# A change to a kernel

A Trainium2 kernel in Tile for eight cores. Each change is traced through the code before it is run; then its result is given, and at the end why.

## The reference

~~~python
import numpy as np
import jax
import jax.numpy as jnp
def _softmax(x, axis=-1):
    return jax.nn.softmax(x, axis=axis)
def _gelu(x):
    return jax.nn.gelu(x, approximate=True)
def _silu(x):
    return jax.nn.silu(x)
def _sigmoid(x):
    return jax.nn.sigmoid(x)
def _layernorm(x, axis=-1, eps=1e-5):
    m = jnp.mean(x, axis=axis, keepdims=True)
    v = jnp.var(x, axis=axis, keepdims=True)
    return (x - m) / jnp.sqrt(v + eps)
def _scatter_add(tgt, idx, src, axis=0):
    return tgt.at[idx].add(src)
def _segment_sum(src, seg, n):
    return jax.ops.segment_sum(src, seg, n)
kernel_name = 'mk_adj_preln_d2_adj_512_5e125e'
def setup_float32(seed: int = 0):
    np.random.seed(seed)
    _w = jnp.asarray
    def _rec_inputs():
        import jax
        import jax.numpy as jnp
        _gk = jax.random.key(0)
        x = 7.22e-05 + 1 * jax.random.normal(jax.random.fold_in(_gk, 1), (128, 128, 512), jnp.float32)
        _w = (1.0 + jnp.arange(128, dtype=jnp.float32)) ** -0.5
        _w = _w / _w.mean()
        _pij = jnp.clip(0.125 * _w[:, None] * _w[None, :], 0.0, 1.0)
        _a = jax.random.uniform(jax.random.fold_in(_gk, 2), (128, 128, 128)) < _pij
        _a = jnp.logical_or(_a, jnp.swapaxes(_a, -1, -2))
        _a = jnp.logical_or(_a, jnp.eye(128, dtype=bool))
        _af = _a.astype(jnp.float32)
        _af = _af * jax.random.uniform(jax.random.fold_in(_gk, 3), (128, 128, 128), jnp.float32, 0.05, 1)
        adj = _af
        return x, adj
    x, adj = _rec_inputs()
    def _L0_gnn_setup():
        import jax, jax.numpy as jnp
        import numpy as np
        EPS_LN = 1e-05
        def hypergraph_conv(x, adj, W, b):
            N, C, _ = adj.shape
            H = (adj != 0).astype(x.dtype)
            w = adj.reshape(N, -1)[:, :C]
            xw = jnp.einsum('ncd,hd->nch', x, W)
            Dn = jnp.einsum('nce,ne->nc', H, w)
            Dn = jnp.where(Dn > 0, 1.0 / Dn, 0.0)
            Be = H.sum(axis=1)
            Be = jnp.where(Be > 0, 1.0 / Be, 0.0)
            m = Be[:, :, None] * jnp.einsum('nce,nch->neh', H, xw)
            out = Dn[:, :, None] * jnp.einsum('nce,neh->nch', H, m)
            return out + b
        def layer_norm(x, g, b):
            mu = jnp.mean(x, axis=-1, keepdims=True)
            var = jnp.var(x, axis=-1, keepdims=True)
            return (x - mu) * jax.lax.rsqrt(var + EPS_LN) * g + b
        key = jax.random.key(0)
        ks = jax.random.split(key, 4)
        N, C, Din, Dh, Dout = (16, 1024, 512, 1024, 512)
        x = jax.random.normal(ks[0], (N, C, Din), dtype=jnp.float32)
        adj = jax.random.uniform(ks[1], (N, C, C), dtype=jnp.float32, minval=0.1, maxval=1.0)
        W1 = jax.random.normal(ks[2], (Dh, Din), dtype=jnp.float32) * (1.0 / np.sqrt(Din))
        b1 = jnp.zeros((Dh,), dtype=jnp.float32)
        gamma = jnp.ones((Dh,), dtype=jnp.float32)
        beta = jnp.zeros((Dh,), dtype=jnp.float32)
        W2 = jax.random.normal(ks[3], (Dout, Dh), dtype=jnp.float32) * (1.0 / np.sqrt(Dh))
        b2 = jnp.zeros((Dout,), dtype=jnp.float32)
        return {'x': x, 'adj': adj, 'W1': W1, 'b1': b1, 'gamma': gamma, 'beta': beta, 'W2': W2, 'b2': b2}
    _L0_gnn_all = _L0_gnn_setup()
    _L0_gnn_in = {k: v for k, v in _L0_gnn_all.items() if k in ('W1', 'b1', 'gamma', 'beta', 'W2', 'b2', )}
    del _L0_gnn_all
    def _L1_gnn_setup():
        import jax, jax.numpy as jnp
        import numpy as np
        EPS = 1e-06
        key = jax.random.key(0)
        k1, k2, k3 = jax.random.split(key, 3)
        B, N, F, O = (8, 4096, 512, 512)
        x = jax.random.normal(k1, (B, N, F), dtype=jnp.float32)
        adj = jax.random.uniform(k2, (B, N, N), dtype=jnp.float32)
        W = jax.random.normal(k3, (O, 2 * F), dtype=jnp.float32) * (1.0 / np.sqrt(2 * F))
        return {'x': x, 'adj': adj, 'W': W}
    _L1_gnn_all = _L1_gnn_setup()
    _L1_gnn_in = {k: v for k, v in _L1_gnn_all.items() if k in ('W', )}
    del _L1_gnn_all
    return {
        "x": x,
        "adj": adj,
        "L0_gnn_W1": _L0_gnn_in["W1"],
        "L0_gnn_b1": _L0_gnn_in["b1"],
        "L0_gnn_gamma": _L0_gnn_in["gamma"],
        "L0_gnn_beta": _L0_gnn_in["beta"],
        "L0_gnn_W2": _L0_gnn_in["W2"],
        "L0_gnn_b2": _L0_gnn_in["b2"],
        "L1_gnn_W": _L1_gnn_in["W"],
    }
def reference_float32(x, adj, L0_gnn_W1, L0_gnn_b1, L0_gnn_gamma, L0_gnn_beta, L0_gnn_W2, L0_gnn_b2, L1_gnn_W):
    import jax
    import jax.numpy as jnp
    def _L0_gnn_ref(x, adj, W1, b1, gamma, beta, W2, b2):
        import jax, jax.numpy as jnp
        import numpy as np
        EPS_LN = 1e-05
        def hypergraph_conv(x, adj, W, b):
            N, C, _ = adj.shape
            H = (adj != 0).astype(x.dtype)
            w = adj.reshape(N, -1)[:, :C]
            xw = jnp.einsum('ncd,hd->nch', x, W)
            Dn = jnp.einsum('nce,ne->nc', H, w)
            Dn = jnp.where(Dn > 0, 1.0 / Dn, 0.0)
            Be = H.sum(axis=1)
            Be = jnp.where(Be > 0, 1.0 / Be, 0.0)
            m = Be[:, :, None] * jnp.einsum('nce,nch->neh', H, xw)
            out = Dn[:, :, None] * jnp.einsum('nce,neh->nch', H, m)
            return out + b
        def layer_norm(x, g, b):
            mu = jnp.mean(x, axis=-1, keepdims=True)
            var = jnp.var(x, axis=-1, keepdims=True)
            return (x - mu) * jax.lax.rsqrt(var + EPS_LN) * g + b
        h = jax.nn.relu(hypergraph_conv(x, adj, W1, b1))
        h = layer_norm(h, gamma, beta)
        y = hypergraph_conv(h, adj, W2, b2)
        return y + x
    def _L1_gnn_ref(x, adj, W):
        import jax, jax.numpy as jnp
        import numpy as np
        EPS = 1e-06
        deg = jnp.sum(adj, axis=-1, keepdims=True)
        agg = jnp.einsum('bij,bjf->bif', adj, x) / jnp.maximum(deg, EPS)
        cat = jnp.concatenate([x, agg], axis=2)
        out = jnp.einsum('bnf,of->bno', cat, W)
        return jax.nn.relu(out)
    h = jnp.maximum(_layernorm(x, axis=-1), 0.0)
    x = x + _L0_gnn_ref(h, adj, L0_gnn_W1, L0_gnn_b1, L0_gnn_gamma, L0_gnn_beta, L0_gnn_W2, L0_gnn_b2)
    h = jnp.maximum(_layernorm(x, axis=-1), 0.0)
    x = x + _L1_gnn_ref(h, adj, L1_gnn_W)
    return x
def setup_inputs():
    return {k: jnp.asarray(v).astype(jnp.bfloat16) for k, v in setup_float32(0).items()}
def reference(**inputs):
    out = reference_float32(**{k: v.astype(jnp.float32) for k, v in inputs.items()})
    return jax.tree.map(lambda v: v.astype(jnp.bfloat16), out)
~~~

## The kernel

This version passes the check below.

~~~python
from contextlib import ExitStack
import concourse.bass as bass
from concourse import mybir
from concourse.libnrt import get_dma_mask_from_physical, logical_to_physical_core_id
from concourse.masks import make_identity
BF = mybir.dt.bfloat16
F32 = mybir.dt.float32
ALU = mybir.AluOpType
ACTF = mybir.ActivationFunctionType
AX = mybir.AxisListType
ENG = mybir.EngineType
P = 128
NB = 16
NP = NB // 2
D = 512
DH = 1024
KD = D // P
KH = DH // P
NARMS = 256
ND = 13
def input_shard_spec():
    return {
        "x": (("core_a", "core_b", "hbm"), None, None),
        "adj": (("core_a", "core_b", "hbm"), None, None),
    }
def kernel(tc, ins, outs):
    with ExitStack() as es:
        _kernel(tc, ins, outs, es)
def _kernel(tc, ins, outs, es):
    nc = tc.nc
    x, adj = ins["x"], ins["adj"]
    W1, b1 = ins["L0_gnn_W1"], ins["L0_gnn_b1"]
    gamma, beta = ins["L0_gnn_gamma"], ins["L0_gnn_beta"]
    W2, b2, W = ins["L0_gnn_W2"], ins["L0_gnn_b2"], ins["L1_gnn_W"]
    out = outs[0]
    def pool(name, bufs, space=None):
        kw = {} if space is None else {"space": space}
        return es.enter_context(tc.tile_pool(name=name, bufs=bufs, **kw))
    PS = bass.MemoryType.PSUM
    const = pool("const", 1)
    landp = pool("land", 1)
    dramp = pool("landd", 1, bass.MemoryType.DRAM)
    sp_ = pool("setup", 1)
    gp = pool("gp", 3)
    bp = pool("bp", 4)
    sm = pool("small", 4)
    pab = pool("pab", 2, PS)
    pc = pool("pc", 1, PS)
    pst = pool("pst", 1, PS)
    pye = pool("pye", 2, PS)
    pd = pool("pd", 2, PS)
    land_s = landp.tile([P, NB - ND, 7, D], BF, name="land_s")
    land_d = dramp.tile([ND, 7, P, D], BF, name="land_d")
    bw2_d = dramp.tile([KD, P], F32, name="bw2_d")
    chunks = [(0, 2), (2, 2), (4, 4), (8, 8)]
    chunk_of = {b: ci for ci, (s, n) in enumerate(chunks) for b in range(s, s + n)}
    xs, adjs, wbs = [], [], []
    for ci, (s, n) in enumerate(chunks):
        xs.append(sp_.tile([P, n, D], BF, name=f"x{ci}"))
        adjs.append(sp_.tile([P, n, P], BF, name=f"adj{ci}"))
        wbs.append(sp_.tile([P, n, P], BF, name=f"wb{ci}"))
    def load_adj(ci, eng):
        s, n = chunks[ci]
        eng.dma_start(out=adjs[ci][:], in_=adj[s:s + n, :, :].rearrange("n c e -> c n e"))
    def load_wb(ci, eng):
        s, n = chunks[ci]
        eng.dma_start(out=wbs[ci][:], in_=adj[s:s + n, 0, :].partition_broadcast(P))
    def load_x(ci, eng):
        s, n = chunks[ci]
        eng.dma_start(out=xs[ci][:], in_=x[s:s + n, :, :].rearrange("n c d -> c n d"))
    w1t = const.tile([P, KD, DH], BF, name="w1t")
    w2t = const.tile([P, KH, D], BF, name="w2t")
    wt = const.tile([P, KH, D], BF, name="wt")
    vec = const.tile([24, P], BF, name="vec")
    b2b = const.tile([P, D], BF, name="b2b")
    load_adj(0, nc.sync)
    load_wb(0, nc.scalar)
    load_x(0, nc.sync)
    nc.sync.dma_start_transpose(out=w1t[:], in_=W1[:, :])
    nc.gpsimd.dma_start(out=vec[0:8, :], in_=b1[:].rearrange("(k p) -> k p", p=P))
    nc.gpsimd.dma_start(out=vec[8:16, :], in_=gamma[:].rearrange("(k p) -> k p", p=P))
    nc.gpsimd.dma_start(out=vec[16:24, :], in_=beta[:].rearrange("(k p) -> k p", p=P))
    load_adj(1, nc.sync)
    load_wb(1, nc.sync)
    load_x(1, nc.sync)
    nc.sync.dma_start_transpose(out=w2t[:], in_=W2[:, :])
    load_adj(2, nc.sync)
    load_wb(2, nc.sync)
    load_x(2, nc.sync)
    nc.sync.dma_start(out=b2b[:], in_=b2[:].partition_broadcast(P))
    load_adj(3, nc.sync)
    load_wb(3, nc.sync)
    ident = const.tile([P, P], BF, name="ident")
    make_identity(nc, ident[:])
    eps = const.tile([P, 1], F32, name="eps")
    nc.vector.memset(eps[:], 1e-5)
    ones = const.tile([P, P], BF, name="ones")
    nc.vector.memset(ones[:], 1.0)
    warm = const.tile([P, 1], F32, name="warm")
    nc.scalar.activation(warm[:], eps[:], ACTF.Sqrt)
    vcol = const.tile([P, 24], F32, name="vcol")
    gcol = const.tile([P, KH], BF, name="gcol")
    bcol = const.tile([P, KH], BF, name="bcol")
    gb = const.tile([P, KH, P], BF, name="gb")
    w2c = const.tile([P, KH, D], BF, name="w2c")
    wmean = const.tile([P, D], F32, name="wmean")
    bw2c = const.tile([P, KD], F32, name="bw2c")
    bw2 = const.tile([P, D], F32, name="bw2")
    def prep_vec():
        vps = pd.tile([P, 24], BF, tag="d", name="vps")
        nc.tensor.transpose(vps[:], vec[:], ident[0:24, 0:24])
        nc.vector.tensor_copy(vcol[:], vps[:])
        nc.vector.tensor_scalar(out=gcol[:], in0=vcol[:, 8:16], scalar1=1.0 / DH, scalar2=None, op0=ALU.mult)
        nc.vector.tensor_copy(bcol[:], vcol[:, 16:24])
        nc.vector.tensor_copy(gb[:], gcol[:].unsqueeze(2).to_broadcast([P, KH, P]))
    def prep_w2():
        mps = pc.tile([P, D], F32, tag="c", name="mps")
        for k in range(KH):
            nc.tensor.matmul(mps[:], lhsT=gb[:, k, :], rhs=w2t[:, k, :], start=(k == 0), stop=(k == KH - 1))
        nc.scalar.copy(wmean[:], mps[:])
        bps = pst.tile([P, KD], F32, tag="s", name="bps")
        for o in range(KD):
            for k in range(KH):
                nc.tensor.matmul(bps[:, o:o + 1], lhsT=w2t[:, k, o * P:(o + 1) * P], rhs=bcol[:, k:k + 1],
                                 start=(k == 0), stop=(k == KH - 1))
        nc.scalar.copy(bw2c[:], bps[:])
        nc.sync.dma_start(out=bw2_d[:, :].rearrange("o p -> p o"), in_=bw2c[:])
        nc.sync.dma_start(out=bw2[:], in_=bw2_d[:, :].rearrange("o p -> (o p)").partition_broadcast(P))
        for k in range(KH):
            if k > 4:
                w2g = gp.tile([P, D], BF, tag="w2g", name="w2g", bufs=2)
                nc.scalar.activation(w2g[:], w2t[:, k, :], ACTF.Copy, scale=vcol[:, 8 + k:9 + k])
                nc.gpsimd.tensor_tensor(out=w2c[:, k, :], in0=w2g[:], in1=wmean[:], op=ALU.subtract)
                continue
            nc.vector.scalar_tensor_tensor(out=w2c[:, k, :], in0=w2t[:, k, :], scalar=vcol[:, 8 + k:9 + k], in1=wmean[:],
                                           op0=ALU.mult, op1=ALU.subtract)
    st = {}
    def setup_h(ci):
        s, n = chunks[ci]
        at, wb = adjs[ci], wbs[ci]
        T = lambda nm: sp_.tile([P, n, P], BF, name=f"{nm}{ci}")
        H, HT, HDT = T("H"), T("HT"), T("HDT")
        nc.vector.tensor_scalar(out=H[:], in0=at[:], scalar1=0.0, scalar2=None, op0=ALU.not_equal)
        (nc.gpsimd if ci == 3 else nc.vector).tensor_tensor(out=wb[:], in0=H[:], in1=wb[:], op=ALU.mult)
        if ci < 2:
            hps = pd.tile([P, n, P], BF, tag="d", name="hps")
            for b in range(n):
                nc.tensor.transpose(hps[:, b, :], H[:, b, :], ident[:])
            nc.scalar.copy(HT[:], hps[:])
        else:
            nc.sync.dma_start_transpose(out=HT[:], in_=H[:].rearrange("p n e -> p (n e)"))
        dn = sp_.tile([P, n], F32, name=f"dn{ci}")
        nc.vector.tensor_reduce(out=dn[:], in_=wb[:], axis=AX.X, op=ALU.add)
        dpos = sp_.tile([P, n], F32, name=f"dpos{ci}")
        nc.vector.tensor_scalar(out=dpos[:], in0=dn[:], scalar1=0.0, scalar2=None, op0=ALU.is_gt)
        nc.vector.tensor_scalar(out=dn[:], in0=dn[:], scalar1=1e-30, scalar2=None, op0=ALU.max)
        nc.vector.reciprocal(dn[:], dn[:])
        nc.vector.tensor_tensor(out=dn[:], in0=dn[:], in1=dpos[:], op=ALU.mult)
        if ci < 3:
            for b in range(n):
                nc.vector.tensor_scalar(out=wb[:, b, :], in0=H[:, b, :], scalar1=dn[:, b:b + 1], scalar2=None, op0=ALU.mult)
        else:
            nc.gpsimd.tensor_tensor(out=wb[:], in0=H[:], in1=dn[:].unsqueeze(2).to_broadcast([P, n, P]), op=ALU.mult)
        st["h", ci] = H
        st["c", ci] = (HT, HDT)
    def setup_be(ci):
        s, n = chunks[ci]
        H = st["h", ci]
        bps = pst.tile([P, n], F32, tag="s", name="beps")
        for b in range(n):
            nc.tensor.matmul(bps[:, b:b + 1], lhsT=H[:, b, :], rhs=ones[:, 0:1], start=True, stop=True)
        be = sp_.tile([P, n], F32, name=f"be{ci}")
        bpos = sp_.tile([P, n], F32, name=f"bpos{ci}")
        nc.vector.tensor_scalar(out=bpos[:], in0=bps[:], scalar1=0.0, scalar2=None, op0=ALU.is_gt)
        nc.vector.tensor_scalar(out=be[:], in0=bps[:], scalar1=1.0, scalar2=None, op0=ALU.max)
        nc.vector.reciprocal(be[:], be[:])
        nc.vector.tensor_tensor(out=be[:], in0=be[:], in1=bpos[:], op=ALU.mult)
        st["be", ci] = be
    def setup_hd(ci):
        s, n = chunks[ci]
        HT, HDT = st["c", ci]
        wb, be = wbs[ci], st["be", ci]
        if ci < 2:
            dps = pd.tile([P, n, P], BF, tag="d", name="hdps")
            for b in range(n):
                nc.tensor.transpose(dps[:, b, :], wb[:, b, :], ident[:])
            src = dps
        else:
            nc.sync.dma_start_transpose(out=HDT[:], in_=wb[:].rearrange("p n e -> p (n e)"))
            src = HDT
        if ci < 3:
            for b in range(n):
                nc.vector.tensor_scalar(out=HDT[:, b, :], in0=src[:, b, :], scalar1=be[:, b:b + 1], scalar2=None, op0=ALU.mult)
        else:
            nc.gpsimd.tensor_tensor(out=HDT[:], in0=HDT[:], in1=be[:].unsqueeze(2).to_broadcast([P, n, P]), op=ALU.mult)
    def setup_an(ci):
        s, n = chunks[ci]
        at = adjs[ci]
        dg = sp_.tile([P, n], F32, name=f"dg{ci}")
        nc.vector.tensor_reduce(out=dg[:], in_=at[:], axis=AX.X, op=ALU.add)
        nc.vector.tensor_scalar(out=dg[:], in0=dg[:], scalar1=1e-6, scalar2=None, op0=ALU.max)
        nc.vector.reciprocal(dg[:], dg[:])
        if ci < 2:
            for b in range(n):
                nc.vector.tensor_scalar(out=at[:, b, :], in0=at[:, b, :], scalar1=dg[:, b:b + 1], scalar2=None, op0=ALU.mult)
        else:
            nc.gpsimd.tensor_tensor(out=at[:], in0=at[:], in1=dg[:].unsqueeze(2).to_broadcast([P, n, P]), op=ALU.mult)
        anT = sp_.tile([P, n, P], BF, name=f"anT{ci}")
        if ci < 2:
            nps = pd.tile([P, n, P], BF, tag="d", name="nps")
            for b in range(n):
                nc.tensor.transpose(nps[:, b, :], at[:, b, :], ident[:])
            nc.scalar.copy(anT[:], nps[:])
        else:
            nc.sync.dma_start_transpose(out=anT[:], in_=at[:].rearrange("p n e -> p (n e)"))
        st["an", ci] = anT
    def ln_small(mv, n, tag):
        sd = sm.tile([P, n], F32, tag=f"sd{tag}", name="sd")
        nc.scalar.activation(sd[:], mv[:, :, 1], ACTF.Sqrt, bias=eps[:])
        rs = sm.tile([P, n], F32, tag=f"rs{tag}", name="rs")
        nc.vector.reciprocal(rs[:], sd[:])
        nm = sm.tile([P, n], F32, tag=f"nm{tag}", name="nm")
        nc.vector.scalar_tensor_tensor(out=nm[:], in0=mv[:, :, 0], scalar=-1.0, in1=rs[:], op0=ALU.mult, op1=ALU.mult)
        return rs, nm
    def ln1(p):
        ci = chunk_of[2 * p]
        o = 2 * p - chunks[ci][0]
        xt = xs[ci]
        mv = sm.tile([P, 2, 2], F32, tag="mv1", name="mv1")
        for b in range(2):
            bs = sm.tile([P, 6], F32, tag="bs1", name="bs1")
            nc.vector.bn_stats(out=bs[:], in_=xt[:, o + b, :])
            nc.vector.bn_aggr(out=mv[:, b, :], in_=bs[:])
        rs, nm = ln_small(mv, 2, "a")
        h = gp.tile([P, 2, D], BF, tag="h", name="h", bufs=5)
        for b in range(2):
            nc.scalar.activation(h[:, b, :], xt[:, o + b, :], ACTF.Relu, bias=nm[:, b:b + 1], scale=rs[:, b:b + 1])
        st["h", p, 0] = h
    def resid(p):
        ci = chunk_of[2 * p]
        o = 2 * p - chunks[ci][0]
        xt, h = xs[ci], st["h", p, 0]
        t = gp.tile([P, 2, D], BF, tag="t", name="t", bufs=3)
        for b in range(2):
            nc.gpsimd.tensor_tensor(out=t[:, b, :], in0=xt[:, o + b, :], in1=b2b[:], op=ALU.add)
            nc.gpsimd.tensor_tensor(out=t[:, b, :], in0=t[:, b, :], in1=h[:, b, :], op=ALU.add)
        st["t", p] = t
    def stage_g(p):
        ci = chunk_of[2 * p]
        o = 2 * p - chunks[ci][0]
        HT, HDT = st["c", ci]
        aps = pst.tile([P, 2, P], F32, tag="s", name="aps")
        for b in range(2):
            nc.tensor.matmul(aps[:, b, :], lhsT=HT[:, o + b, :], rhs=HDT[:, o + b, :], start=True, stop=True)
        AT = gp.tile([P, 2, P], BF, tag="AT", name="AT", bufs=5)
        nc.scalar.copy(AT[:], aps[:])
        st["AT", p] = AT
    def stage_a(p):
        h, AT = st["h", p, 0], st["AT", p]
        aht = gp.tile([P, KD, 2 * P], BF, tag="aht", name="aht")
        for k2 in range(KD // 2):
            ps = pd.tile([P, 2, 2, P], F32, tag="d", name="psa")
            for kk in range(2):
                k = 2 * k2 + kk
                for b in range(2):
                    nc.tensor.matmul(ps[:, kk, b, :], lhsT=h[:, b, k * P:(k + 1) * P], rhs=AT[:, b, :], start=True, stop=True)
            (nc.scalar.copy if k2 else nc.vector.tensor_copy)(aht[:, 2 * k2:2 * k2 + 2, :], ps[:].rearrange("p k b c -> p k (b c)"))
        st["aht", p] = aht
    def stage_b(p, half):
        aht = st["aht", p]
        if half == 0:
            st["r", p] = gp.tile([P, 2, KH, 2 * P], BF, tag="r", name="r")
        r = st["r", p]
        for m2 in range(half * KH // 4, (half + 1) * KH // 4):
            ps = pab.tile([P, 2, 2 * P], F32, tag="ab", name="psb")
            for mm in range(2):
                m = 2 * m2 + mm
                for k in range(KD):
                    nc.tensor.matmul(ps[:, mm, :], lhsT=w1t[:, k, m * P:(m + 1) * P], rhs=aht[:, k, :], start=(k == 0), stop=(k == KD - 1))
            for mm in range(2):
                m = 2 * m2 + mm
                nc.scalar.activation(r[:, 0, m, :], ps[:, mm, :], ACTF.Relu, bias=vcol[:, m:m + 1])
    def tree(p, half):
        r = st["r", p]
        s0, s1, s2 = half * 4, half * 4 + 2, half * 4 + 4
        nc.vector.tensor_tensor(out=r[:, 1, s0:s2, :], in0=r[:, 0, s0:s2, :], in1=r[:, 0, s0:s2, :], op=ALU.mult)
        t2 = gp.tile([P, 2, 2, 2 * P], BF, tag="t2", name="t2", bufs=2)
        nc.vector.tensor_tensor(out=t2[:], in0=r[:, :, s0:s1, :], in1=r[:, :, s1:s2, :], op=ALU.add)
        th = gp.tile([P, 2, 2 * P], BF, tag=f"th{half}", name="th", bufs=2)
        nc.vector.tensor_tensor(out=th[:], in0=t2[:, :, 0, :], in1=t2[:, :, 1, :], op=ALU.add)
        st["th", p, half] = th
        if half == 1:
            t1 = gp.tile([P, 2, 2 * P], BF, tag="t1", name="t1", bufs=2)
            (nc.gpsimd if p else nc.vector).tensor_tensor(out=t1[:], in0=st["th", p, 0][:], in1=th[:], op=ALU.add)
            st["t1", p] = t1
    def stats(p):
        t1 = st["t1", p]
        sps = pst.tile([P, 2, 2], F32, tag="s", name="sps")
        for j in range(2):
            for b in range(2):
                nc.tensor.matmul(sps[:, j, b:b + 1], lhsT=t1[:, j, b * P:(b + 1) * P], rhs=ones[:, 0:1], start=True, stop=True)
        m = sm.tile([P, 2, 2], F32, tag="m", name="m")
        nc.vector.tensor_scalar(out=m[:], in0=sps[:], scalar1=1.0 / DH, scalar2=None, op0=ALU.mult)
        v = sm.tile([P, 2], F32, tag="v", name="v")
        nc.vector.tensor_tensor(out=v[:], in0=m[:, 0, :], in1=m[:, 0, :], op=ALU.mult)
        nc.vector.tensor_tensor(out=v[:], in0=m[:, 1, :], in1=v[:], op=ALU.subtract)
        nc.vector.tensor_scalar(out=v[:], in0=v[:], scalar1=0.0, scalar2=None, op0=ALU.max)
        sd = sm.tile([P, 2], F32, tag="sdc", name="sdc")
        nc.scalar.activation(sd[:], v[:], ACTF.Sqrt, bias=eps[:])
        rs = sm.tile([P, 2], F32, tag="rsc", name="rsc")
        nc.vector.reciprocal(rs[:], sd[:])
        st["rs", p] = rs
    def stage_c(i):
        p, b = divmod(i, 2)
        r = st["r", p]
        cps = pc.tile([P, D], F32, tag="c", name="cps")
        for k in range(KH):
            nc.tensor.matmul(cps[:], lhsT=r[:, 0, k, b * P:(b + 1) * P], rhs=w2c[:, k, :], start=(k == 0), stop=(k == KH - 1))
        rs = st["rs", p]
        xw = bp.tile([P, D], BF, tag="xw", name="xw")
        nc.vector.scalar_tensor_tensor(out=xw[:], in0=cps[:], scalar=rs[:, b:b + 1], in1=bw2[:], op0=ALU.mult, op1=ALU.add)
        st["xw", i] = xw
    def stage_y(i):
        p, b = divmod(i, 2)
        AT, t, xw = st["AT", p], st["t", p], st["xw", i]
        yps = pye.tile([P, D], F32, tag="ye", name="yps")
        nc.tensor.matmul(yps[:], lhsT=AT[:, b, :], rhs=xw[:], start=True, stop=True)
        x1 = bp.tile([P, D], F32, tag="x1", name="x1")
        nc.vector.tensor_tensor(out=x1[:], in0=yps[:], in1=t[:, b, :], op=ALU.add)
        bs = sm.tile([P, 6], F32, tag="bs2", name="bs2")
        nc.vector.bn_stats(out=bs[:], in_=x1[:])
        mv = sm.tile([P, 1, 2], F32, tag="mv2", name="mv2")
        nc.vector.bn_aggr(out=mv[:, 0, :], in_=bs[:])
        rs, nm = ln_small(mv, 1, "b")
        h2 = bp.tile([P, D], BF, tag="h2", name="h2")
        nc.scalar.activation(h2[:], x1[:], ACTF.Relu, bias=nm[:], scale=rs[:])
        st["x1", i], st["h2", i] = x1, h2
    def stage_d(i):
        ci = chunk_of[i]
        o = i - chunks[ci][0]
        anT = st["an", ci]
        h2 = st["h2", i]
        cat = bp.tile([P, KD, 2, P], BF, tag="cat", name="cat")
        for k2 in range(KD // 2):
            dps = pd.tile([P, 2, 2, P], F32, tag="d", name="dps")
            for kk in range(2):
                k = 2 * k2 + kk
                nc.tensor.matmul(dps[:, kk, 0, :], lhsT=h2[:, k * P:(k + 1) * P], rhs=ident[:], start=True, stop=True)
                nc.tensor.matmul(dps[:, kk, 1, :], lhsT=h2[:, k * P:(k + 1) * P], rhs=anT[:, o, :], start=True, stop=True)
            nc.scalar.copy(cat[:, 2 * k2:2 * k2 + 2, :, :], dps[:])
        st["cat", i] = cat
    def stage_e(i):
        cat, x1 = st["cat", i], st["x1", i]
        late = i >= NB - 2
        ops = (pab if late else pye).tile([P, D], F32, tag="ab" if late else "ye", name="ops")
        j = 0
        for k in range(KD):
            for half in range(2):
                nc.tensor.matmul(ops[:], lhsT=cat[:, k, half, :], rhs=wt[:, half * KD + k, :], start=(j == 0), stop=(j == KH - 1))
                j += 1
        ob = bp.tile([P, D], BF, tag="ob", name="ob", bufs=10)
        nc.vector.scalar_tensor_tensor(out=ob[:], in0=ops[:], scalar=0.0, in1=x1[:], op0=ALU.max, op1=ALU.add)
        send(i, ob, coll["cc"])
    out_r = out[:, :, :].rearrange("(r n) c d -> n r c d", r=8)
    def send(n, ob, cc):
        for arm in tc.SwitchCoreId([ENG.Pool, ENG.SP], n=NARMS):
            lg = arm.logical
            rank = lg % 8
            phys = lambda r: logical_to_physical_core_id(lg - rank + r, arm.node_id_4, trn_type="TRN2")
            root = phys(0)
            if rank == 0:
                if n == 0:
                    cc.wait_entry_barrier(synchronizes=[])
                total = sum(bin(get_dma_mask_from_physical(phys(r), root)).count("1") for r in range(1, 8))
                nc.sync.dma_start(out=out[n, :, :], in_=ob[:])
                if n < ND:
                    src, dst = land_d[n, :, :, :], out_r[n, 1:8, :, :]
                else:
                    src, dst = land_s[:, n - ND, :, :], out_r[n, 1:8, :, :].rearrange("r c d -> c r d")
                cc.wait_inc(cc.sems[n], total, acquire=[src])
                nc.sync.dma_start(out=dst, in_=src)
            else:
                dst = land_d[n, rank - 1, :, :] if n < ND else land_s[:, n - ND, rank - 1, :]
                cc.remote_dma(dst, ob[:], remote_sem=cc.sems[n], pid=root % 8, routing_id=arm.pa.rid,
                              dma_engine_mask=get_dma_mask_from_physical(phys(rank), root))
    coll = {}
    def open_cc():
        coll["cc"] = es.enter_context(tc.collective(replica_groups=[list(range(8))], shared_outs=[land_d[:], land_s[:]], sems=NB))
    with tc.manual_schedule(engines={ENG.PE}):
        setup_h(0)
        setup_be(0)
        setup_hd(0)
        ln1(0)
        stage_g(0)
        prep_vec()
        stage_a(0)
        stage_b(0, 0)
        setup_h(1)
        setup_be(1)
        stage_b(0, 1)
        setup_hd(1)
        ln1(1)
        prep_w2()
        stage_g(1)
        stage_a(1)
        resid(0)
        tree(0, 0)
        tree(0, 1)
        stage_b(1, 0)
        stats(0)
        setup_h(2)
        setup_be(2)
        setup_hd(2)
        nc.sync.dma_start_transpose(out=wt[:], in_=W[:, :])
        load_x(3, nc.sync)
        ln1(2)
        stage_b(1, 1)
        for i in range(NB):
            p, b = divmod(i, 2)
            q = p + 2
            if i == 0:
                stage_g(2)
                stage_c(0)
                stage_a(2)
            else:
                if b == 0 and q < NP:
                    stage_a(q)
                stage_c(i)
            if b == 1 and p + 1 < NP:
                stats(p + 1)
            if i >= 2:
                stage_e(i - 2)
            elif q < NP:
                stage_b(q, b)
            if b == 1 and q + 1 < NP:
                stage_g(q + 1)
            stage_y(i)
            if i == 0:
                setup_an(0)
                tree(1, 0)
                tree(1, 1)
            elif i == 1:
                tree(2, 0)
                tree(2, 1)
                setup_an(1)
            elif b == 1 and q < NP:
                tree(q, 0)
            elif b == 0 and p > 1 and q - 1 < NP:
                tree(q - 1, 1)
            if i >= 1:
                stage_d(i - 1)
            if i >= 2 and q < NP:
                stage_b(q, b)
            if b == 0 and q + 1 < NP:
                ln1(q + 1)
            if b == 0 and p + 1 < NP:
                resid(p + 1)
            if i == 0:
                setup_h(3)
                setup_an(2)
            if i == 1:
                setup_be(3)
                setup_hd(3)
                setup_an(3)
                open_cc()
        stage_e(NB - 2)
        stage_d(NB - 1)
        stage_e(NB - 1)
~~~

## The check

Each version is built for the chip and then run in the instruction-level simulator with its race detector on. The run must end, and the outputs must be finite and agree with the reference within bounds. A version can fail by a data race, a semaphore race, a deadlock, NaN or inf, wrong values, a read of memory that it has not written, or a refusal by the build. The simulator fills memory that was never written with NaN and refuses most reads of bytes that still belong to an earlier tile. Tile gives a tile its slot at its first write; tiles of one tag take their slots in the order in which the code first writes them, while other ready work may be reordered; a deadlock over slots is found when the kernel is built.

## Change 1, to the kernel above

~~~diff
--- before.py
+++ after.py
@@ -51,7 +51,6 @@
     pd = pool("pd", 2, PS)
     land_s = landp.tile([P, NB - ND, 7, D], BF, name="land_s")
     land_d = dramp.tile([ND, 7, P, D], BF, name="land_d")
-    bw2_d = dramp.tile([KD, P], F32, name="bw2_d")
     chunks = [(0, 2), (2, 2), (4, 4), (8, 8)]
     chunk_of = {b: ci for ci, (s, n) in enumerate(chunks) for b in range(s, s + n)}
     xs, adjs, wbs = [], [], []
@@ -73,75 +72,79 @@
     wt = const.tile([P, KH, D], BF, name="wt")
     vec = const.tile([24, P], BF, name="vec")
     b2b = const.tile([P, D], BF, name="b2b")
-    load_adj(0, nc.sync)
-    load_wb(0, nc.scalar)
-    load_x(0, nc.sync)
-    nc.sync.dma_start_transpose(out=w1t[:], in_=W1[:, :])
-    nc.gpsimd.dma_start(out=vec[0:8, :], in_=b1[:].rearrange("(k p) -> k p", p=P))
-    nc.gpsimd.dma_start(out=vec[8:16, :], in_=gamma[:].rearrange("(k p) -> k p", p=P))
-    nc.gpsimd.dma_start(out=vec[16:24, :], in_=beta[:].rearrange("(k p) -> k p", p=P))
-    load_adj(1, nc.sync)
-    load_wb(1, nc.sync)
-    load_x(1, nc.sync)
-    nc.sync.dma_start_transpose(out=w2t[:], in_=W2[:, :])
-    load_adj(2, nc.sync)
-    load_wb(2, nc.sync)
-    load_x(2, nc.sync)
-    nc.sync.dma_start(out=b2b[:], in_=b2[:].partition_broadcast(P))
-    load_adj(3, nc.sync)
-    load_wb(3, nc.sync)
     ident = const.tile([P, P], BF, name="ident")
-    make_identity(nc, ident[:])
     eps = const.tile([P, 1], F32, name="eps")
-    nc.vector.memset(eps[:], 1e-5)
     ones = const.tile([P, P], BF, name="ones")
-    nc.vector.memset(ones[:], 1.0)
     warm = const.tile([P, 1], F32, name="warm")
-    nc.scalar.activation(warm[:], eps[:], ACTF.Sqrt)
+    def begin():
+        load_adj(0, nc.sync)
+        load_wb(0, nc.scalar)
+        load_x(0, nc.sync)
+        nc.sync.dma_start(out=vec[0:8, :], in_=b1[:].rearrange("(k p) -> k p", p=P))
+        nc.scalar.dma_start(out=vec[8:16, :], in_=gamma[:].rearrange("(k p) -> k p", p=P))
+        nc.sync.dma_start_transpose(out=w1t[:], in_=W1[:, :])
+        make_identity(nc, ident[:])
+        nc.gpsimd.dma_start(out=vec[16:24, :], in_=beta[:].rearrange("(k p) -> k p", p=P))
+        load_adj(1, nc.sync)
+        load_wb(1, nc.sync)
+        load_x(1, nc.sync)
+        nc.sync.dma_start(out=b2b[:], in_=b2[:].partition_broadcast(P))
+        nc.sync.dma_start_transpose(out=w2t[:], in_=W2[:, :])
+        load_adj(2, nc.sync)
+        load_wb(2, nc.sync)
+        load_x(2, nc.sync)
+        nc.vector.memset(eps[:], 1e-5)
+        nc.vector.memset(ones[:], 1.0)
+        nc.scalar.activation(warm[:], eps[:], ACTF.Sqrt)
     vcol = const.tile([P, 24], F32, name="vcol")
-    gcol = const.tile([P, KH], BF, name="gcol")
-    bcol = const.tile([P, KH], BF, name="bcol")
-    gb = const.tile([P, KH, P], BF, name="gb")
+    gbcol = const.tile([P, KH, 2], BF, name="gbcol")
+    wdiag = const.tile([P, 2, KD, P], BF, name="wdiag")
     w2c = const.tile([P, KH, D], BF, name="w2c")
     wmean = const.tile([P, D], F32, name="wmean")
-    bw2c = const.tile([P, KD], F32, name="bw2c")
+    wsum = const.tile([P, 2, KD], F32, name="wsum")
     bw2 = const.tile([P, D], F32, name="bw2")
     def prep_vec():
         vps = pd.tile([P, 24], BF, tag="d", name="vps")
         nc.tensor.transpose(vps[:], vec[:], ident[0:24, 0:24])
         nc.vector.tensor_copy(vcol[:], vps[:])
-        nc.vector.tensor_scalar(out=gcol[:], in0=vcol[:, 8:16], scalar1=1.0 / DH, scalar2=None, op0=ALU.mult)
-        nc.vector.tensor_copy(bcol[:], vcol[:, 16:24])
-        nc.vector.tensor_copy(gb[:], gcol[:].unsqueeze(2).to_broadcast([P, KH, P]))
-    def prep_w2():
-        mps = pc.tile([P, D], F32, tag="c", name="mps")
-        for k in range(KH):
-            nc.tensor.matmul(mps[:], lhsT=gb[:, k, :], rhs=w2t[:, k, :], start=(k == 0), stop=(k == KH - 1))
-        nc.scalar.copy(wmean[:], mps[:])
-        bps = pst.tile([P, KD], F32, tag="s", name="bps")
+        nc.vector.tensor_scalar(out=gbcol[:, :, 0], in0=vcol[:, 8:16], scalar1=1.0 / DH, scalar2=None, op0=ALU.mult)
+        nc.vector.tensor_copy(gbcol[:, :, 1], vcol[:, 16:24])
+    def prep_sums():
+        bps = pst.tile([P, KD, 2], F32, tag="s", name="bps")
         for o in range(KD):
             for k in range(KH):
-                nc.tensor.matmul(bps[:, o:o + 1], lhsT=w2t[:, k, o * P:(o + 1) * P], rhs=bcol[:, k:k + 1],
+                nc.tensor.matmul(bps[:, o, :], lhsT=w2t[:, k, o * P:(o + 1) * P], rhs=gbcol[:, k, :],
                                  start=(k == 0), stop=(k == KH - 1))
-        nc.scalar.copy(bw2c[:], bps[:])
-        nc.sync.dma_start(out=bw2_d[:, :].rearrange("o p -> p o"), in_=bw2c[:])
-        nc.sync.dma_start(out=bw2[:], in_=bw2_d[:, :].rearrange("o p -> (o p)").partition_broadcast(P))
-        for k in range(KH):
-            if k > 4:
-                w2g = gp.tile([P, D], BF, tag="w2g", name="w2g", bufs=2)
-                nc.scalar.activation(w2g[:], w2t[:, k, :], ACTF.Copy, scale=vcol[:, 8 + k:9 + k])
-                nc.gpsimd.tensor_tensor(out=w2c[:, k, :], in0=w2g[:], in1=wmean[:], op=ALU.subtract)
-                continue
-            nc.vector.scalar_tensor_tensor(out=w2c[:, k, :], in0=w2t[:, k, :], scalar=vcol[:, 8 + k:9 + k], in1=wmean[:],
-                                           op0=ALU.mult, op1=ALU.subtract)
+        nc.vector.tensor_copy(wsum[:], bps[:].rearrange("p o j -> p j o"))
+        for j in range(2):
+            for o in range(KD):
+                nc.vector.tensor_scalar(out=wdiag[:, j, o, :], in0=ident[:], scalar1=wsum[:, j, o:o + 1], scalar2=None, op0=ALU.mult)
+    def prep_rows():
+        mps = pc.tile([P, D], F32, tag="c", name="mps")
+        nc.tensor.matmul(mps[:], lhsT=ones[:], rhs=wdiag[:, 0, :, :], start=True, stop=True)
+        b2ps = pye.tile([P, D], F32, tag="ye", name="b2ps")
+        nc.tensor.matmul(b2ps[:], lhsT=ones[:], rhs=wdiag[:, 1, :, :], start=True, stop=True)
+        nc.scalar.copy(wmean[:], mps[:])
+        nc.scalar.copy(bw2[:], b2ps[:])
+    w2gs = {}
+    def prep_w2g(ks):
+        for k in ks:
+            w2g = gp.tile([P, D], BF, tag="w2g", name="w2g", bufs=3)
+            nc.scalar.activation(w2g[:], w2t[:, k, :], ACTF.Copy, scale=vcol[:, 8 + k:9 + k])
+            w2gs[k] = w2g
+    def prep_w2c(ks):
+        for k in ks:
+            if k in w2gs:
+                nc.gpsimd.tensor_tensor(out=w2c[:, k, :], in0=w2gs[k][:], in1=wmean[:], op=ALU.subtract)
+            else:
+                nc.vector.scalar_tensor_tensor(out=w2c[:, k, :], in0=w2t[:, k, :], scalar=vcol[:, 8 + k:9 + k], in1=wmean[:],
+                                               op0=ALU.mult, op1=ALU.subtract)
     st = {}
     def setup_h(ci):
         s, n = chunks[ci]
-        at, wb = adjs[ci], wbs[ci]
         T = lambda nm: sp_.tile([P, n, P], BF, name=f"{nm}{ci}")
         H, HT, HDT = T("H"), T("HT"), T("HDT")
-        nc.vector.tensor_scalar(out=H[:], in0=at[:], scalar1=0.0, scalar2=None, op0=ALU.not_equal)
-        (nc.gpsimd if ci == 3 else nc.vector).tensor_tensor(out=wb[:], in0=H[:], in1=wb[:], op=ALU.mult)
+        nc.vector.tensor_scalar(out=H[:], in0=adjs[ci][:], scalar1=0.0, scalar2=None, op0=ALU.not_equal)
         if ci < 2:
             hps = pd.tile([P, n, P], BF, tag="d", name="hps")
             for b in range(n):
@@ -149,20 +152,23 @@
             nc.scalar.copy(HT[:], hps[:])
         else:
             nc.sync.dma_start_transpose(out=HT[:], in_=H[:].rearrange("p n e -> p (n e)"))
+        st["h", ci] = H
+        st["c", ci] = (HT, HDT)
+    def setup_dn(ci):
+        s, n = chunks[ci]
+        wb, H = wbs[ci], st["h", ci]
+        (nc.gpsimd if ci == 3 else nc.vector).tensor_tensor(out=wb[:], in0=H[:], in1=wb[:], op=ALU.mult)
         dn = sp_.tile([P, n], F32, name=f"dn{ci}")
         nc.vector.tensor_reduce(out=dn[:], in_=wb[:], axis=AX.X, op=ALU.add)
-        dpos = sp_.tile([P, n], F32, name=f"dpos{ci}")
-        nc.vector.tensor_scalar(out=dpos[:], in0=dn[:], scalar1=0.0, scalar2=None, op0=ALU.is_gt)
-        nc.vector.tensor_scalar(out=dn[:], in0=dn[:], scalar1=1e-30, scalar2=None, op0=ALU.max)
-        nc.vector.reciprocal(dn[:], dn[:])
-        nc.vector.tensor_tensor(out=dn[:], in0=dn[:], in1=dpos[:], op=ALU.mult)
+        dr = sp_.tile([P, n], F32, name=f"dr{ci}")
+        nc.vector.tensor_scalar(out=dr[:], in0=dn[:], scalar1=1e-30, scalar2=None, op0=ALU.max)
+        nc.vector.reciprocal(dr[:], dr[:])
+        nc.vector.scalar_tensor_tensor(out=dn[:], in0=dn[:], scalar=0.0, in1=dr[:], op0=ALU.is_gt, op1=ALU.mult)
         if ci < 3:
             for b in range(n):
                 nc.vector.tensor_scalar(out=wb[:, b, :], in0=H[:, b, :], scalar1=dn[:, b:b + 1], scalar2=None, op0=ALU.mult)
         else:
             nc.gpsimd.tensor_tensor(out=wb[:], in0=H[:], in1=dn[:].unsqueeze(2).to_broadcast([P, n, P]), op=ALU.mult)
-        st["h", ci] = H
-        st["c", ci] = (HT, HDT)
     def setup_be(ci):
         s, n = chunks[ci]
         H = st["h", ci]
@@ -170,11 +176,8 @@
         for b in range(n):
             nc.tensor.matmul(bps[:, b:b + 1], lhsT=H[:, b, :], rhs=ones[:, 0:1], start=True, stop=True)
         be = sp_.tile([P, n], F32, name=f"be{ci}")
-        bpos = sp_.tile([P, n], F32, name=f"bpos{ci}")
-        nc.vector.tensor_scalar(out=bpos[:], in0=bps[:], scalar1=0.0, scalar2=None, op0=ALU.is_gt)
         nc.vector.tensor_scalar(out=be[:], in0=bps[:], scalar1=1.0, scalar2=None, op0=ALU.max)
         nc.vector.reciprocal(be[:], be[:])
-        nc.vector.tensor_tensor(out=be[:], in0=be[:], in1=bpos[:], op=ALU.mult)
         st["be", ci] = be
     def setup_hd(ci):
         s, n = chunks[ci]
@@ -222,7 +225,7 @@
         nm = sm.tile([P, n], F32, tag=f"nm{tag}", name="nm")
         nc.vector.scalar_tensor_tensor(out=nm[:], in0=mv[:, :, 0], scalar=-1.0, in1=rs[:], op0=ALU.mult, op1=ALU.mult)
         return rs, nm
-    def ln1(p):
+    def ln1_stats(p):
         ci = chunk_of[2 * p]
         o = 2 * p - chunks[ci][0]
         xt = xs[ci]
@@ -231,11 +234,24 @@
             bs = sm.tile([P, 6], F32, tag="bs1", name="bs1")
             nc.vector.bn_stats(out=bs[:], in_=xt[:, o + b, :])
             nc.vector.bn_aggr(out=mv[:, b, :], in_=bs[:])
-        rs, nm = ln_small(mv, 2, "a")
+        st["mv", p] = mv
+    def ln1_h(p, both=False):
+        ci = chunk_of[2 * p]
+        o = 2 * p - chunks[ci][0]
+        xt = xs[ci]
+        rs, nm = ln_small(st["mv", p], 2, "a")
         h = gp.tile([P, 2, D], BF, tag="h", name="h", bufs=5)
         for b in range(2):
-            nc.scalar.activation(h[:, b, :], xt[:, o + b, :], ACTF.Relu, bias=nm[:, b:b + 1], scale=rs[:, b:b + 1])
+            if b and both:
+                nc.vector.tensor_scalar(out=h[:, b, :], in0=xt[:, o + b, :], scalar1=rs[:, b:b + 1], scalar2=nm[:, b:b + 1],
+                                        op0=ALU.mult, op1=ALU.add)
+                nc.vector.tensor_scalar(out=h[:, b, :], in0=h[:, b, :], scalar1=0.0, scalar2=None, op0=ALU.max)
+            else:
+                nc.scalar.activation(h[:, b, :], xt[:, o + b, :], ACTF.Relu, bias=nm[:, b:b + 1], scale=rs[:, b:b + 1])
         st["h", p, 0] = h
+    def ln1(p):
+        ln1_stats(p)
+        ln1_h(p)
     def resid(p):
         ci = chunk_of[2 * p]
         o = 2 * p - chunks[ci][0]
@@ -291,14 +307,20 @@
         st["th", p, half] = th
         if half == 1:
             t1 = gp.tile([P, 2, 2 * P], BF, tag="t1", name="t1", bufs=2)
-            (nc.gpsimd if p else nc.vector).tensor_tensor(out=t1[:], in0=st["th", p, 0][:], in1=th[:], op=ALU.add)
+            nc.gpsimd.tensor_tensor(out=t1[:], in0=st["th", p, 0][:], in1=th[:], op=ALU.add)
             st["t1", p] = t1
+    def square(p, half):
+        r = st["r", p]
+        nc.gpsimd.tensor_tensor(out=r[:, 1, half * 4:half * 4 + 4, :], in0=r[:, 0, half * 4:half * 4 + 4, :],
+                                in1=r[:, 0, half * 4:half * 4 + 4, :], op=ALU.mult)
     def stats(p):
-        t1 = st["t1", p]
         sps = pst.tile([P, 2, 2], F32, tag="s", name="sps")
+        r, t1 = st["r", p], st.get(("t1", p))
         for j in range(2):
             for b in range(2):
-                nc.tensor.matmul(sps[:, j, b:b + 1], lhsT=t1[:, j, b * P:(b + 1) * P], rhs=ones[:, 0:1], start=True, stop=True)
+                for k in range(KH if t1 is None else 1):
+                    lhsT = r[:, j, k, b * P:(b + 1) * P] if t1 is None else t1[:, j, b * P:(b + 1) * P]
+                    nc.tensor.matmul(sps[:, j, b:b + 1], lhsT=lhsT, rhs=ones[:, 0:1], start=(k == 0), stop=(t1 is not None or k == KH - 1))
         m = sm.tile([P, 2, 2], F32, tag="m", name="m")
         nc.vector.tensor_scalar(out=m[:], in0=sps[:], scalar1=1.0 / DH, scalar2=None, op0=ALU.mult)
         v = sm.tile([P, 2], F32, tag="v", name="v")
@@ -387,38 +409,52 @@
     def open_cc():
         coll["cc"] = es.enter_context(tc.collective(replica_groups=[list(range(8))], shared_outs=[land_d[:], land_s[:]], sems=NB))
     with tc.manual_schedule(engines={ENG.PE}):
-        setup_h(0)
-        setup_be(0)
-        setup_hd(0)
-        ln1(0)
-        stage_g(0)
-        prep_vec()
-        stage_a(0)
-        stage_b(0, 0)
-        setup_h(1)
-        setup_be(1)
-        stage_b(0, 1)
-        setup_hd(1)
-        ln1(1)
-        prep_w2()
-        stage_g(1)
-        stage_a(1)
-        resid(0)
-        tree(0, 0)
-        tree(0, 1)
-        stage_b(1, 0)
-        stats(0)
-        setup_h(2)
-        setup_be(2)
-        setup_hd(2)
-        nc.sync.dma_start_transpose(out=wt[:], in_=W[:, :])
-        load_x(3, nc.sync)
-        ln1(2)
-        stage_b(1, 1)
+        with tc.manual_schedule(engines={ENG.DVE, ENG.Activation, ENG.Pool, ENG.SP}):
+            begin()
+            setup_h(0)
+            setup_dn(0)
+            setup_be(0)
+            ln1_stats(0)
+            setup_hd(0)
+            ln1_h(0, both=True)
+            stage_g(0)
+            prep_vec()
+            stage_a(0)
+            resid(0)
+            stage_b(0, 0)
+            square(0, 0)
+            setup_h(1)
+            setup_dn(1)
+            setup_be(1)
+            ln1_stats(1)
+            stage_b(0, 1)
+            square(0, 1)
+            setup_hd(1)
+            ln1_h(1, both=True)
+            stage_g(1)
+            prep_sums()
+            setup_h(2)
+            load_adj(3, nc.sync)
+            load_wb(3, nc.sync)
+            setup_dn(2)
+            prep_w2g([5, 6, 7])
+            prep_rows()
+            stage_a(1)
+            prep_w2c([5, 6, 7])
+            stage_b(1, 0)
+            setup_be(2)
+            prep_w2c([0, 1, 2, 3, 4])
+            setup_hd(2)
+            nc.sync.dma_start_transpose(out=wt[:], in_=W[:, :])
+            load_x(3, nc.sync)
+            ln1(2)
+            stage_b(1, 1)
+            resid(1)
         for i in range(NB):
             p, b = divmod(i, 2)
             q = p + 2
             if i == 0:
+                stats(0)
                 stage_g(2)
                 stage_c(0)
                 stage_a(2)
@@ -453,7 +489,7 @@
                 stage_b(q, b)
             if b == 0 and q + 1 < NP:
                 ln1(q + 1)
-            if b == 0 and p + 1 < NP:
+            if b == 0 and 0 < p < NP - 1:
                 resid(p + 1)
             if i == 0:
                 setup_h(3)
~~~

### Trace

1. Hunks in order.
 - The DRAM tile `bw2_d` goes.
 - The first loads move into `begin()`. Loads of `adj3` and `wb3` move to the later prologue. Two `vec` loads change queue.
 - `gcol`, `bcol`, `gb` and `bw2c` become `gbcol`, `wdiag` and `wsum`. `prep_w2` becomes `prep_sums` (tag "s"), `prep_rows` (tags "c" and "ye"), `prep_w2g` (tag "w2g", 3 slots) and `prep_w2c`.
 - `setup_h` is split: the mask, the reduction, `dn` and the scaling of `wb` move to the new `setup_dn`.
 - `setup_be` loses `bpos`.
 - `ln1` is split, with a VectorE path under `both`.
 - `tree` always puts `t1` on gpsimd. `square` is new, and `stats` may sum `r` directly.
 - The prologue is reordered under a second `manual_schedule`. `stats(0)` moves to i=0 and `resid(1)` into the prologue.

2. `begin()`: does each constant get its write before its first read? `make_identity`, the `eps` and `ones` memsets and the three `vec` slices (0:8, 8:16, 16:24) all sit in `begin()`, which is called before `setup_h(0)`. `w1t`, `w2t` and `b2b` are loaded there too. All DMA transposes remain on the SP queue, so no second transposing stream appears. Every name has its writer.

3. `prep_sums`: `bps[:, o, :]` is [128,2] and `gbcol[:, k, :]` is [128,2]. For o=0, k runs 0..7 with start at k=0; o=1 starts only after o=0 has finished. The Trainium skill's PSUM page says that a starting matmul clears the bank's bits and not its data, so the finished columns keep their sums; the same holds for o=3. `wsum` takes "p j o", shape [128,2,4], which matches. `wdiag` gets 2·4 blocks of `ident` times an fp32 per-partition scalar.

4. `prep_rows`: out[p, o·128+c] = Σ_q 1·wdiag[q,0,o,c] = wsum[c,0,o]. That is the mean of column o·128+c on every partition, as `wmean` needs. The moving operand has 4·128 = 512 columns and the output 512 fp32, one bank. The operand is [128,4,128] against an output of [128,512]: equal counts and different ranks. No printed line shows whether the builder compares ranks, so a small doubt stays. The bf16 rounding of `wdiag` is about 2e-6 on a mean near 1e-3; times a sum near 700 it gives about 1e-3, below the rounding of the bf16 `w2c`. j=1 gives `bw2` the same way; beta is zero.

5. `w2g`: k=5,6,7 take three slots, and `prep_w2c([5, 6, 7])` reads them. No fourth allocation exists, so no slot wait arises. Then k=0..4 run on VectorE. All eight `w2c` slices are written before `stage_c(0)`. GpSimd touches only SBUF here: `w2g`, `wmean`, `w2c`.

6. `setup_be` without `bpos`: for an empty column be becomes 1 instead of 0. That hyperedge's row of HT is all zero, so its product stays zero where HDT is finite. No change in value.

7. `setup_dn` arithmetic: dr = 1/max(dn,1e-30), then (dn > 0)·dr. For dn=0 this is 0·1e30 = 0. Correct wherever it is called.

8. `ln1_h(both=True)`: b=1 computes x·rs+nm and then max 0, the same function. `mv` is tag "mv1" with 4 slots, and at most two are live.

9. `square` and `stats(0)`: `square(0,0)` writes r[:,1,0:4] after `stage_b(0,0)` fills r[:,0,0:4]; `square(0,1)` does 4:8. `stats(0)` finds no "t1" for p=0 and sums k=0..7 for each (j,b), four groups one after another. `stats(1)` at i=1 finds t1 from `tree(1,1)` at i=0. `stats(0)` precedes `stage_c(0)`, which reads st["rs",0]. Sound.

10. Could fixed order deadlock over slots? Tag "s" goes beps0, aps0, beps1, aps1, bps, beps2, sps0, aps2; each has its reader inside its own function, before the next allocation. "d" holds two slots, each read in place. mps and b2ps are copied out at once. "t" has 3 slots: t0, t1, then t2 at i=2 and t3 at i=4, after `stage_y(1)` has read t0. "r" has 3: r3 at i=2, after `stage_c(1)` has read r0. Every reader stands before the allocation that needs its slot, so no cycle shows.

11. `resid`: the prologue does 0 and 1; the loop condition `0 < p < NP - 1` with b=0 does p+1 = 2..7. All eight are covered once.

12. Is `setup_dn` called for every chunk? The prologue calls `setup_dn(0)`, `setup_dn(1)` and `setup_dn(2)`. For chunk 3 the last hunk shows `if i == 0:` and `setup_h(3)` as context, followed by the unchanged `setup_an(2)`; i=1 has `setup_be(3)`, `setup_hd(3)`, `setup_an(3)` and `open_cc()`. The new `setup_h` ends with `st["c", ci] = (HT, HDT)` and does not call `setup_dn`. So the branch `nc.gpsimd if ci == 3` inside `setup_dn` never runs.

13. Following it: `wbs[3]` was loaded by `load_wb(3, nc.sync)` with adj[n,0,:] on every partition. `setup_hd(3)` transposes that raw tile, so HDT[e,c] = w[e]·be[e], the same for all c, where H[c,e]·Dn[c]·be[e] is needed. `stage_g(4)` to `stage_g(7)` use it for batches 8..15. The bytes are written, so no NaN arises and no unwritten read is reported.

14. Size of the error: row 0 of adj is dense, about 0.75 or more filled with mean near 0.5, so Σ_e w[e] is tens. The correct weights total Σ_e H[c,e]·Dn[c], about 2. All nodes of a graph also get the same column of AT. The y term added in `stage_y` is therefore several times too large and wrong per node, and `ob` adds x1 directly. Half of each core's batches are far off, yet finite; `ln_small` has eps.

15. Weighing: the missing `setup_dn(3)` is certain on every schedule and shows when outputs are compared. The rank question in `prep_rows` could stop the build first but is only a doubt, and no race or slot cycle was found. The forecast is finite wrong values in batches 8 to 15 of each core.

Verdict before the run: it gives wrong values (chance of passing: 3 in 100).

### Result

The version gave wrong values.

~~~text
AssertionError: relative error 1.281698e+01 > 2e-2
assert 12.816983673847002 < 0.02
~~~

## Trying a fix

Step 12 found this fault. The relative error 1.281698e+01 against the bound 2e-2 fits the oversized term of step 14. The repair has to supply `setup_dn(3)` after `setup_h(3)` at i=0, before `setup_hd(3)` reads `wbs[3]`; chunks 0, 1 and 2 already have theirs.

~~~diff
--- before.py
+++ after.py
@@ -494,4 +494,5 @@
             if i == 0:
                 setup_h(3)
+                setup_dn(3)
                 setup_an(2)
             if i == 1:
~~~

With the call, `wbs[3]` holds H times `dn` before `setup_hd(3)` transposes it, as in the kernel before the change. It adds the small tiles `dn3` and `dr3` in the setup pool, where `dpos3` and `bpos3` are gone, and takes no PSUM. What remains is a second fault hidden so far in batches 0 to 7 or in the `wdiag` rounding; the build has already accepted `prep_rows`, so that doubt is gone. Chance of passing: 92 in 100.

The patched version passed the check.

The pass confirms that `setup_dn(3)` was all that was missing; the patched version was not run on a chip. The patch cures the fault and keeps the whole change, giving up none of its reordering. The call could also stand at i=1 before `setup_hd(3)`, since nothing reads the scaled `wbs[3]` earlier. The second fault that the forecast left open in batches 0 to 7 or in the rounding of `wdiag` did not show.

## Why change 1 failed

The rule: a tile that is loaded raw and scaled in place must be scaled before the first consumer that needs the scaled values, for every chunk. Before change 1, `setup_h(3)` masked, summed and scaled `wbs[3]` itself, so each call of `setup_h` protected the later `setup_hd` of its chunk. The layer norm between the two convolutions removes most of the scale from the first, but nothing removes it from the second. A chip would compute the same wrong numbers (not run).

The trace in hindsight. The forecast was right. Step 12 decided it by listing the calls of `setup_dn` per chunk, and step 13 followed the raw tile to batches 8 to 15. Step 14's "several times too large" is loose: Σ_e w[e] is about 56 (128 entries, about 0.83 filled, mean 0.525), which against about 2 gives a factor near 28. The rank question of step 4, [128,4,128] against [128,512], is settled for builder and simulator: the failing version reached the comparison, and the patched version passed with `prep_rows` unchanged. The fixed order of step 10 built as well. Step 4 left its doubt open rather than guess.

To carry over. When a change splits a per-chunk setup function in two, list the calls of the new half for every chunk index, including those in loop lines that the diff leaves as context, and check that each comes before the chunk's first consumer. A tile updated in place and loaded by DMA counts as written even if its scaling step is missing, so the fault appears only as wrong values.
